# A change to a kernel

A Trainium2 kernel in raw Bass. Each change is traced through the code before it is run; then its result is given, and at the end why.

## The inputs

From the reference program:

~~~python
kernel_name = 'mk_early_fusion_d1_tok_img256_r4_7dc271'
~~~

The reference program's inputs, by name, type and shape:

~~~text
x: float32 [32, 64, 64, 3]
txt: float32 [32, 77, 64]
L0_tok_fc0_w: float32 [3, 64]
L0_tok_fc0_b: float32 [64]
L0_tok_w1r: float32 [4, 64, 64, 16, 16]
L0_tok_w1i: float32 [4, 64, 64, 16, 16]
L0_tok_w2r: float32 [4, 64, 64, 16, 16]
L0_tok_w2i: float32 [4, 64, 64, 16, 16]
L0_tok_pw_w: float32 [4, 64, 64]
L0_tok_pw_b: float32 [4, 64]
L0_tok_gamma: float32 [4, 64]
L0_tok_beta: float32 [4, 64]
L0_tok_fc1_w: float32 [64, 128]
L0_tok_fc1_b: float32 [128]
L0_tok_fc2_w: float32 [128, 1]
L0_tok_fc2_b: float32 [1]
L0_attn_Wqkv: float32 [64, 1536]
L0_attn_bqkv: float32 [1536]
L0_attn_W0: float32 [512, 64]
L0_attn_b0: float32 [64]
L0_ffn_gate_w: float32 [64, 16]
L0_ffn_gate_b: float32 [16]
L0_ffn_w1: float32 [16, 64, 128]
L0_ffn_w2: float32 [16, 64, 128]
L0_ffn_w3: float32 [16, 128, 64]
~~~

## The kernel

This version passes the check below. Parts that the changes do not touch are left out, as marked.

~~~python
import numpy as np
import concourse.bass as bass
from concourse import mybir
from contextlib import ExitStack
IMG, SIDE, CH, WIDTH, LAYERS = 32, 64, 3, 64, 4
M1, M2 = 16, 16
PAIRS = IMG // 2
PX = SIDE * SIDE
KY, KX = 2 * M1, M2
MODES = KY * KX
CHUNKS = 8
CM = MODES // CHUNKS
# ... lines 13 to 16 left out
TXT, D = 77, 64
SEQ = SIDE + TXT
TOK = IMG * SEQ
EPS = 1e-5
def dft_constants():
# ... lines 22 to 24 left out
    ident = np.eye(128)
# ... lines 26 to 43 left out
    rows = np.array([2 * (16 * h + i) + r for r in range(2) for h in range(2) for i in range(16)])
# ... lines 45 to 48 left out
    return np.concatenate(parts, axis=1).astype(np.float32)
NCONST = 128 + 128 + 128 + 256 + 128 + 256 + 128
NEARLY = 768
FR = 6
def build_fno(nc, small, x6, fc0, fc0T, fc0b, wmix, pwT, pwb, gamma, beta, consts, z_d, X_d, G_d, layers=LAYERS):
    f32, f32r = mybir.dt.float32, mybir.dt.float32r
    ALU, ACT, AX = mybir.AluOpType, mybir.ActivationFunctionType, mybir.AxisListType
    ctx = ExitStack()
    with ctx:
        def sb(name, shape, dt=f32):
            return ctx.enter_context(nc.sbuf_tensor(name, shape, dt))
        def sem(name):
            return ctx.enter_context(nc.semaphore(name))
        mem = sb("mem", [128, 16384 + 16384 + W_EARLY * 1024])
        cst = sb("cst", [128, NCONST])
# ... lines 64 to 66 left out
        P = [ctx.enter_context(nc.psum_tensor(f"P{i}", [128, 512], f32)) for i in range(8)]
        ident, f1r, f2r = cst[:, 0:128], cst[:, 128:256], cst[:, 256:384]
# ... lines 69 to 101 left out
        rstd, std = small[:, 14:15], small[:, 15:16]
# ... lines 103 to 105 left out
        S = {n: sem(n) for n in (
            "s_const", "w_loaded", "z_zero", "sp_phase", "s_zero", "s_w0", "s_parload",
            "a0_pe", "a0_ev", "a0_mx", "a0_re", "a0_im", "sgA", "sgD",
            "z_gelu", "pT1", "pF1", "pT2", "pF2", "pX", "eT1", "eF1", "eT2", "eF2", "eXd", "eXa",
            "pM", "eMd", "eMa",
            "pI1", "pT3", "pY", "eI1", "eT3", "eY", "eS", "z_gelu_c",
# ... lines 112 to 160 left out
        def over_steps(eng, body, last=PAIRS // 2 + 1):
# ... lines 162 to 295 left out
        def _(pe):
            pe.wait_ge(S["s_const"], 32)
            pe.wait_ge(S["x0_load"], 16)
            def tr(out, in_):
# ... lines 300 to 354 left out
            def inv(l, first):
# ... lines 356 to 362 left out
                def step(t, u, q):
# ... lines 364 to 372 left out
                    if a.ok and a.q % 2 == 0:
# ... lines 374 to 376 left out
                        for m in range(8):
                            for w in range(2):
                                image, half = image_half(l, a.q // 2, w)
# ... lines 380 to 384 left out
                    if a.ok:
# ... lines 386 to 391 left out
                        banks = P[4 + 2 * (a.q % 2):6 + 2 * (a.q % 2)]
# ... lines 393 to 407 left out
            def fwd(l):
                enter(pe, "pe", 2 * l + 1)
                b16, b32, b64, b128 = ((l - 1) * n for n in (16, 32, 64, 128))
                def step(t, u, q):
# ... lines 412 to 440 left out
                    if a.ok:
# ... lines 442 to 445 left out
                        for g in range(4):
                            for r in range(2):
                                rows = slice(r * 64, r * 64 + 64)
                                if l % 2 == 0:
                                    src = hTq[a.s % 2][rows, :].rearrange("p (i c) -> p i c", c=128)[:, :, g * 32:g * 32 + 32]
                                    out = P[2 + r][g * 32:g * 32 + 32, o:o + 256].rearrange("p (i c) -> p i c", c=32)
                                else:
                                    src = hTq[a.s % 2][rows, :].rearrange("p (i h c) -> p i h c", h=2, c=64)[:, :, :, g * 16:g * 16 + 16]
# ... lines 454 to 457 left out
                    if a.ok and a.q % 2 == 1:
# ... lines 459 to 462 left out
                        for r in range(2):
                            for j in range(4):
                                for c in range(2):
                                    rows, x = slice(c * 64, c * 64 + 64), j % 2 * 8
# ... lines 467 to 477 left out
        def _(act):
# ... lines 479 to 531 left out
            def fwd(l):
                enter(act, "act", 2 * l + 1)
                b16, b32, b64, b128 = ((l - 1) * n for n in (16, 32, 64, 128))
                def step(t, u, q):
# ... lines 536 to 540 left out
                    if a.ok and a.q % 2 == 1:
# ... lines 542 to 544 left out
                        order = "p (b c r h i) -> p r h c b i" if l % 2 == 0 else "p (b c r h i) -> p r c h b i"
# ... lines 546 to 549 left out
                    if a.ok and a.q == 0:
                        act.wait_ge(S["pF2"], b32 + a.pair * 2 + 2)
                        wait(act, "pX", b32 + a.pair * 2)
                        order = "p (k g c b) -> p c k g b" if l % 2 == 0 else "p (k c g b) -> p c k g b"
                        for c in range(2):
                            nc.scalar.activation(Xy.rearrange(order, k=8, g=4, c=2)[:, c],
                                                 P[5 + c][:, :].rearrange("p (b g k) -> p k g b", g=4, k=8), ACT.Copy).then_inc(S["eF2"], 1)
# ... lines 557 to 571 left out
        def _(dve):
            chained = [0]
            def link(ins):
                chained[0] += 1
                ins.then_inc(S["chain"], 1)
                dve.wait_ge(S["chain"], chained[0])
            dve.wait_ge(S["s_const"], 32)
            for n, (kind, g, h) in enumerate(A0):
# ... lines 580 to 582 left out
                if kind == "T1":
                    dst = hT[g % 2][:, h * 512:h * 512 + 512].rearrange("p (i c) -> p i c", c=128)[:, :, 0:96]
                    src = P[h][:, :].rearrange("p (i c) -> p i c", c=128)[:, :, 0:96]
                elif kind == "F1":
                    dst = A1[0][0:96, :].rearrange("p (k y) -> p y k", y=SIDE)[:, 16 * g:16 * g + 16]
                    src = P[3 + g % 2][0:96, :].rearrange("p (y k) -> p y k", k=2 * KX)
                elif kind == "T2":
                    dst = hT2[g % 2][:, 0:512].rearrange("p (i c) -> p i c", c=128)[:, :, 0:96]
                    src = P[g % 2][:, :].rearrange("p (i c) -> p i c", c=128)[:, :, 0:96]
                else:
                    for r in range(2):
                        dst = Xx.rearrange("p (r a x y) -> p r x a y", r=2, a=8, x=2)[:, r, g // 2, g % 2 * 4:g % 2 * 4 + 4]
                        src = P[3 + g % 2][0:96, 0:256].rearrange("p (x r y) -> p r x y", x=4, r=2)[:, r]
# ... lines 596 to 598 left out
                nc.vector.tensor_copy(dst, src).then_inc(S["a0_ev"], 1)
# ... lines 600 to 607 left out
            dve.wait_ge(S["a0_re"], PAIRS)
# ... lines 609 to 611 left out
            def mix(l):
# ... lines 613 to 617 left out
                def stage(s):
                    if s >= 3:
                        dve.wait_ge(S["pM"], l * 32 + 2 * s - 4)
                    nc.vector.tensor_scalar(operands(s)[0:64, 1], spectra(s)[64:128], -1.0, None, ALU.mult).then_inc(S["sgD"], 1)
# ... lines 622 to 625 left out
            def inv(l, first):
# ... lines 627 to 633 left out
                if first:
                    nc.vector.tensor_tensor(bias0, P[6][:, 0:1], pwb_c, ALU.add).then_inc(S["eStat"], 1)
# ... lines 636 to 657 left out
                link(nc.vector.tensor_tensor(e2, mv[:, 0:1], mv[:, 0:1], ALU.mult))
                nc.vector.tensor_tensor(st2[:, 1:2], mv[:, 1:2], e2, ALU.add).then_inc(S["sAggr"], 1)
                dve.wait_ge(S["pStat"], l + 2)
                link(nc.vector.tensor_copy(tmp, P[0][:, 0:2]))
                link(nc.vector.tensor_tensor(e2, tmp[:, 0:1], tmp[:, 0:1], ALU.mult))
                nc.vector.tensor_tensor(e2, tmp[:, 1:2], e2, ALU.subtract).then_inc(S["sVar"], 1)
                dve.wait_ge(S["sRstd"], l + 1)
                link(nc.vector.reciprocal(rstd, std))
                link(nc.vector.tensor_tensor(bsc, rstd, gam_c, ALU.mult))
                link(nc.vector.tensor_tensor(e2, tmp[:, 0:1], bsc, ALU.mult))
                link(nc.vector.tensor_tensor(bbi, bet_c, e2, ALU.subtract))
                leave(dve, "dve")
            def fwd(l):
                enter(dve, "dve", 2 * l + 1)
                b16, b32, b64, b128 = ((l - 1) * n for n in (16, 32, 64, 128))
                def step(t, u, q):
# ... lines 674 to 686 left out
                    if a.ok and a.q == 0:
                        dve.wait_ge(S["pX"], b32 + a.pair * 2 + 1)
                        for h in range(2):
                            for r in range(2):
                                last = nc.vector.tensor_copy(spectrum(r, h * PAIRS + a.pair, 0), spectrum_bank(h, r))
                        last.then_inc(S["eXd"], 1)
                over_steps(dve, step, PAIRS // 2 + 2)
            mix(0)
            inv(0, True)
            for l in range(1, layers):
                fwd(l)
                mix(l)
                inv(l, False)
ROWS = 96
PER = TOK // ROWS
HEADS = 8
HP = HEADS // 2
THIRD = TOK // 3
# ... lines 705 to 716 stand in the diff
def build_head(nc, bsc, bbi, z_d, H_d, txt, fc1, fc1b, fc2, fc2b):
    f32 = mybir.dt.float32
    ALU, ACT = mybir.AluOpType, mybir.ActivationFunctionType
    ctx = ExitStack()
    with ctx:
        sb = lambda name, shape, dt=f32: ctx.enter_context(nc.sbuf_tensor(name, shape, dt))
        sem = lambda name: ctx.enter_context(nc.semaphore(name))
        ZS, GS, HS = 3, 8, 3
        zbuf = sb("hz", [128, ZS, 4096])
        g = sb("hg", [128, GS, 1024])
        f1 = sb("hf1", [128, 128])
        fz = sb("hfz", [128, 63])
        bia = sb("hb", [128, 2])
        ob = sb("hob", [128, 2, 512])
        PH = [ctx.enter_context(nc.psum_tensor(f"HP{i}", [128, 1024], f32)) for i in range(HS)]
        PO = [ctx.enter_context(nc.psum_tensor(f"HO{i}", [128, 512], f32)) for i in range(2)]
        zeroed, params, text = sem("h_zeroed"), sem("h_params"), sem("h_text")
        z_in = [[sem(f"h_z{u}{q}") for q in range(4)] for u in range(ZS)]
        h_ready, hid_done, g_ready, out_done, ob_ready = (sem("h_" + n) for n in ("ready", "hid_done", "g_ready", "out_done", "ob_ready"))
        stored = [sem(f"h_stored{u}") for u in range(2)]
# ... lines 737 to 740 left out
        def _(sp):
            sp.dma_start(H_d[:, PX:], txt).then_inc(text, 16)
            sp.dma_start(bia[:, 0:1], fc1b).then_inc(params, 16)
            sp.dma_start(bia[:, 1:2], fc2b.broadcast_to([128, 1])).then_inc(params, 16)
# ... lines 745 to 748 left out
            for p in range(PAIRS + ZS + 1):
                if p < PAIRS:
# ... lines 751 to 755 left out
                if d >= 0:
                    sp.wait_ge(ob_ready, d + 1)
                    for o in range(2):
                        for h in range(2):
                            j = 2 * o + h
                            dst = H_d[h * PAIRS + d, 0:PX].rearrange("(q o n) -> o q n", o=2, n=512)[o]
                            sp.dma_start(dst, ob[32 * j:32 * j + 4, d % 2, :]).then_inc(stored[d % 2], 16)
# ... lines 763 to 769 left out
        def _(act):
            act.wait_ge(params, 80)
            for w in range(HALVES + 1):
                if w < HALVES:
# ... lines 774 to 777 left out
                    nc.scalar.activation(z, z, ACT.Gelu, bias=bbi, scale=bsc).then_inc(h_ready, 1)
                for n in range(4 * (w - 1), 4 * w):
# ... lines 780 to 784 left out
                    nc.scalar.activation(g[:, n % GS, :], PH[n % HS][:, :], ACT.Gelu, bias=bia[:, 0:1]).then_inc(g_ready, 1)
        @block.tensor
        def _(pe):
# ... lines 788 to 798 left out
            for n in range(STEPS_HEAD):
# ... lines 800 to 804 left out
                for h in range(2):
                    r = slice(h * 64, h * 64 + 64)
# ... lines 807 to 813 left out
        def _(dve):
            dve.wait_ge(params, 80)
            for p in range(PAIRS):
                dve.wait_ge(out_done, p * 4 + 4)
                if p >= 2:
                    dve.wait_ge(stored[p % 2], (p // 2) * 64)
                nc.vector.tensor_scalar(ob[:, p % 2, :], PO[p % 2][:, :], bia[:, 1:2], None, ALU.add).then_inc(ob_ready, 1)
def layernorm(nc, ALU, AX, link, dve, act_sqrt, H, xn, stat, n=PER):
    mean, var, rstd = stat[:, 0:n], stat[:, n:2 * n], stat[:, 2 * n:3 * n]
    Hv = H.rearrange("p (j d) -> p j d", d=D)
    first, second = xn[:, :, 0:D], xn[:, :, D:2 * D]
    def over_d(x):
        return x.rearrange("p (j o) -> p j o", o=1).broadcast_to([ROWS, n, D])
    link(nc.vector.tensor_reduce(mean, Hv, axis=AX.X, op=ALU.add))
    link(nc.vector.tensor_scalar(mean, mean, 1.0 / D, None, ALU.mult))
    link(nc.vector.tensor_tensor(first, Hv, over_d(mean), ALU.subtract))
    link(nc.vector.tensor_tensor(second, first, first, ALU.mult))
    link(nc.vector.tensor_reduce(var, second, axis=AX.X, op=ALU.add))
    act_sqrt(var, rstd)
    link(nc.vector.reciprocal(rstd, rstd))
# ... lines 834 to 956 stand in the diff
                js = range(g * 8, min(g * 8 + 8, PER))
                for j in js:
                    last = nc.tensor.matmul(P[2 + g % 2][0:96, (j - g * 8) * D:(j - g * 8) * D + D], oT[:, j:j + 1 + PER * 95:PER], ident[0:D, 0:D], start=True, stop=True, is_transpose=True)
# ... lines 960 to 994 stand in the diff
            def link(ins):
                chained[0] += 1
                ins.then_inc(S["chain"], 1)
# ... lines 998 to 1051 stand in the diff
                h = H[:, g * 512:g * 512 + k * D]
                nc.vector.tensor_tensor(h, P[2 + g % 2][0:96, 0:k * D], h, ALU.add).then_inc(S["done"], 1)
def build_moe(nc, H, out, dT_d, gate, gateb, w12, w3, aconst):
    f32 = mybir.dt.float32
    ALU, ACT, AX = mybir.AluOpType, mybir.ActivationFunctionType, mybir.AxisListType
    ctx = ExitStack()
    with ctx:
        sb = lambda name, shape, dt=f32: ctx.enter_context(nc.sbuf_tensor(name, shape, dt))
        sem = lambda name: ctx.enter_context(nc.semaphore(name))
        TILE, EP, LAG = 4 * ROWS, EXPERTS // 2, 2
        TILES = (PER + 3) // 4
        STEPS = TILES * EP
        def js(t):
            return min(4, PER - 4 * t)
        cst = sb("mc", [96, NACONST])
        order, ident = cst[:, PER + 128:PER + 128 + EXPERTS], cst[:, PER + 128 + EXPERTS:]
        fold = sb("mfold", [128, D])
        xT = sb("mxT", [128, TOK])
        w1s, w3s = sb("mw1", [128, EP, 2 * HID]), sb("mw3", [128, EXPERTS, D])
        gs = sb("mg", [128, EXPERTS])
        scr = sb("mscr", [96, 7 * PER * EXPERTS])
        xn = sb("mxn", [96, PER, 128])
        disp = sb("mdisp", [96, PER * EXPERTS])
        dTs = sb("mdT", [128, 6, 96])
        dB = sb("mdB", [128, 2, EP // 2, TILE])
        dx = sb("mdx", [128, 3, TILE])
        s1 = sb("ms1", [128, 2, 2, TILE])
        hid = sb("mhid", [128, 3, 2, TILE])
        acc = sb("macc", [128, 2, TILE])
        stat = sb("mst", [96, 3 * PER + 1])
        small = sb("msm", [96, 4 * PER])
        gb = sb("mgb", [96, EXPERTS])
        HP2 = [ctx.enter_context(nc.psum_tensor(f"MH{i}", [128, 2, 512], f32)) for i in range(3)]
        MA = ctx.enter_context(nc.psum_tensor("MA", [128, 512], f32))
        MO = ctx.enter_context(nc.psum_tensor("MO", [128, 512], f32))
        S = {n: sem("m_" + n) for n in ("par", "chain", "var", "rstd", "xn", "tr", "xTd", "xTa", "lg", "lgd", "rt", "dt", "dte", "dst", "h1", "h2", "silu", "dx", "prod", "acc", "accd", "ot", "fin", "st")}
        dbs = [sem(f"m_db{u}") for u in range(2)]
        block = ctx.enter_context(nc.Block())
        def bank(i):
            return HP2[i // 2][:, i % 2, :]
        def store_tile(sp, t):
            sp.wait_ge(S["fin"], t + 1)
            o = slice(t * 256, t * 256 + js(t) * D)
# ... lines 1095 to 1101 stand in the diff
                sp.dma_start(w1s[r], w12.rearrange("d (c e) m -> e d c m", e=2)[e]).then_inc(S["par"], 16)
                sp.dma_start(fold[r, :], aconst[0:64, PER + 128 + EXPERTS:PER + 128 + EXPERTS + 64]).then_inc(S["par"], 16)
            sp.dma_start(w3s[:, :, :], w3).then_inc(S["par"], 16)
            sp.dma_start(gb[:, :], gateb.broadcast_to([96, EXPERTS])).then_inc(S["par"], 16)
            sp.wait_ge(S["dte"], 2)
            for g in range(6):
                k = min(8, PER - 8 * g)
                sp.dma_start(dT_d.rearrange("e (j p) -> j e p", p=96)[8 * g:8 * g + k], dTs[0:16 * k, g, :]).then_inc(S["dst"], 16)
            sp.wait_ge(S["dst"], 96)
            d_v = dT_d.rearrange("(c e) n -> e c n", e=2)
            for n in range(2 * TILES):
                t, c, k = n // 2, n % 2 * 4, js(n // 2) * 96
                if n >= 2:
                    sp.wait_ge(S["dx"], 4 * (n - 1))
                for e in range(2):
                    src = d_v[e, c:c + 4, t * TILE:t * TILE + k].rearrange("(o c) n -> o c n", o=1).broadcast_to([64, 4, k])
                    sp.dma_start(dB[e * 64:e * 64 + 64, n % 2, :, 0:k], src).then_inc(dbs[n % 2], 16)
                if n % 2 == 1 and t >= 2:
                    store_tile(sp, t - 2)
            for t in range(TILES - 2, TILES):
                store_tile(sp, t)
            sp.wait_ge(S["st"], 16 * TILES)
        @block.gpsimd
        def _(pool):
            pool.wait_ge(S["xTd"], 6)
            pool.wait_ge(S["xTa"], 6)
            for s in range(STEPS):
# ... lines 1129 to 1134 left out
                nc.gpsimd.tensor_tensor(dx[:, s % 3, 0:k], xT[:, t * TILE:t * TILE + k], dB[:, n % 2, c % 4, 0:k], ALU.mult).then_inc(S["dx"], 1)
        @block.tensor
        def _(pe):
            pe.wait_ge(S["par"], 144)
            pe.wait_ge(S["xn"], 1)
            for g in range(TILES):
                if g >= 4:
                    pe.wait_ge(S["xTd" if g % 2 == 0 else "xTa"], (g - 4) // 2 + 1)
                for i in range(js(g)):
                    last = nc.tensor.matmul(bank(g % 4)[:, i * 96:i * 96 + 96], xn[:, 4 * g + i, :], ident[:, 0:96], start=True, stop=True, is_transpose=True)
                last.then_inc(S["tr"], 1)
            pe.wait_ge(S["xTd"], 6)
            pe.wait_ge(S["xTa"], 6)
            for i in range(24):
                for e in range(2):
                    j, r = 24 * e + i, slice(e * 64, e * 64 + 64)
                    if j < PER:
                        last = nc.tensor.matmul(bank(4 + e)[0:96, i * 16:i * 16 + 16], xT[r, j * 96:j * 96 + 96], gs[r, :], start=True, stop=True)
# ... lines 1153 to 1160 left out
            def output(t):
# ... lines 1162 to 1166 left out
                last.then_inc(S["ot"], 1)
# ... lines 1168 to 1198 left out
        def _(act):
            act.wait_ge(S["var"], 1)
            nc.scalar.activation(stat[:, 2 * PER:3 * PER], stat[:, PER:2 * PER], ACT.Sqrt, bias=stat[:, 3 * PER:3 * PER + 1], scale=1.0 / D).then_inc(S["rstd"], 1)
            for g in range(1, TILES, 2):
                k = js(g) * 96
                act.wait_ge(S["tr"], g + 1)
                nc.scalar.activation(xT[:, g * TILE:g * TILE + k], bank(g % 4)[:, 0:k], ACT.Copy).then_inc(S["xTa"], 1)
            act.wait_ge(S["lgd"], 1)
            lg = scr[:, 0:PER * EXPERTS]
            nc.scalar.activation(lg, lg, ACT.Exp).then_inc(S["lgd"], 1)
            act.wait_ge(S["dt"], 2)
            nc.scalar.activation(dTs[:, 3:6, :], bank(1)[:, 0:288].rearrange("p (g n) -> p g n", n=96), ACT.Copy).then_inc(S["dte"], 1)
            def whole(t):
                act.wait_ge(S["acc"], (t + 1) * EP)
                if t >= 2:
                    act.wait_ge(S["ot"], t - 1)
                nc.scalar.activation(acc[:, t % 2, 0:js(t) * 96], MA[:, 0:js(t) * 96], ACT.Copy).then_inc(S["accd"], 1)
# ... lines 1216 to 1226 left out
        def _(dve):
            chained = [0]
            def link(ins):
                chained[0] += 1
                ins.then_inc(S["chain"], 1)
                dve.wait_ge(S["chain"], chained[0])
            link(nc.vector.memset(stat[:, 3 * PER:], EPS))
            def act_sqrt(var, rstd):
                nc.vector.nop().then_inc(S["var"], 1)
                dve.wait_ge(S["rstd"], 1)
            layernorm(nc, ALU, AX, link, dve, act_sqrt, H, xn[:, :, :], stat).then_inc(S["xn"], 1)
            for g in range(0, TILES, 2):
                k = js(g) * 96
                dve.wait_ge(S["tr"], g + 1)
                nc.vector.tensor_copy(xT[:, g * TILE:g * TILE + k], bank(g % 4)[:, 0:k]).then_inc(S["xTd"], 1)
# ... lines 1242 to 1249 left out
            dve.wait_ge(S["par"], 144)
# ... lines 1251 to 1254 left out
            nc.vector.tensor_tensor(lg, lg, over_e(cols[0]), ALU.subtract).then_inc(S["lgd"], 1)
# ... lines 1256 to 1290 left out
def build(nc, a, out):
# ... lines 1292 to 1295 left out
    H_d = nc.dram_tensor("H_d", (IMG, SEQ * D), f32).ap()
    dT_d = nc.dram_tensor("dT_d", (EXPERTS, TOK), f32).ap()
    with ExitStack() as ctx:
        small = ctx.enter_context(nc.sbuf_tensor("small", [128, 64], f32))
        build_fno(nc, small, a["x6"], a["fc0"], a["fc0T"], a["fc0b"], a["wmix"], a["pwT"], a["pwb"], a["gamma"], a["beta"], a["consts"], z_d, X_d, G_d)
        build_head(nc, small[:, 12:13], small[:, 13:14], z_d, H_d, a["txt"], a["fc1"], a["fc1b"], a["fc2"], a["fc2b"])
        H = ctx.enter_context(nc.sbuf_tensor("H", [ROWS, PER * D], f32))
        build_attention(nc, H[:, :], H_d, a["wqkv"], a["bqkv"], a["w0"], a["b0"], a["aconst"])
        build_moe(nc, H[:, :], out, dT_d, a["gate"], a["gateb"], a["w12"], a["w3"], a["aconst"])
def kernel(**inputs):
# ... lines 1306 to 1314 left out
    wqkv = f["attn_Wqkv"].reshape(D, 3, D, HEADS).transpose(0, 1, 3, 2)
    bqkv = f["attn_bqkv"].reshape(3, D, HEADS).transpose(2, 1, 0).reshape(HP, 128, 3).transpose(1, 2, 0)
# ... lines 1317 to 1344 left out
~~~

## The check

Each version is built for the chip and then run in the instruction-level simulator with its race detector on. The run must end, and the outputs must be finite and agree with the reference within bounds. A version can fail by a data race, a semaphore race, a deadlock, NaN or inf, wrong values, a read of memory that it has not written, or a refusal by the build. The simulator fills memory that was never written with NaN and refuses most reads of bytes that still belong to an earlier tile.

## Change 1, to the kernel above

~~~diff
--- before.py
+++ after.py
@@ -705,12 +705,11 @@
 NT = 376
 EXPERTS, HID = 16, 128
 def attention_constants():
-    h, t = np.arange(96) // 48, np.arange(96) % 48
-    mask = (t[:, None] == np.arange(PER)[None]) * 1.0
-    spread = (h[:, None] == (np.arange(128) // 64)[None]) * 1.0
-    order = np.tile(np.arange(EXPERTS, dtype=np.float64), (96, 1))
-    ident = np.eye(128)[0:96]
-    return np.concatenate([mask, spread, order, ident], axis=1).astype(np.float32)
+    p = np.arange(128)
+    heads = (p[:, None] // 64 == np.arange(2)[None]) * 1.0
+    fill = np.zeros((128, PER + 128 - 2))
+    order = np.tile(np.arange(EXPERTS, dtype=np.float64), (128, 1))
+    return np.concatenate([heads, fill, order, np.eye(128)], axis=1).astype(np.float32)
 NACONST = PER + 128 + EXPERTS + 128
 HALVES = 2 * PAIRS
 STEPS_HEAD = 8 * PAIRS
@@ -834,123 +833,155 @@
     link(nc.vector.tensor_tensor(first, first, over_d(rstd), ALU.mult))
     return nc.vector.tensor_copy(second, first)
 def build_attention(nc, H, H_d, wqkv, bqkv, w0, b0, aconst):
-    f32, f32r = mybir.dt.float32, mybir.dt.float32r
+    f32 = mybir.dt.float32
     ALU, ACT, AX = mybir.AluOpType, mybir.ActivationFunctionType, mybir.AxisListType
     ctx = ExitStack()
     with ctx:
         sb = lambda name, shape, dt=f32: ctx.enter_context(nc.sbuf_tensor(name, shape, dt))
         sem = lambda name: ctx.enter_context(nc.semaphore(name))
-        cst = sb("ac", [96, NACONST])
-        mask, spread, ident = cst[:, 0:PER], cst[:, PER:PER + 128], cst[:, PER + 128 + EXPERTS:]
-        xT = sb("axT", [128, TOK], f32r)
-        whi, wlo = sb("awh", [128, 12, 128], f32r), sb("awl", [128, 12, 128], f32r)
-        bias = sb("ab", [128, 24])
-        VT = sb("aV", [128, HP, TOK])
-        QT = sb("aQ", [128, TOK])
-        KZ = sb("aKZ", [128, ROWS, 2, 48])
-        KZv = KZ[:, :, :, :].rearrange("p (b s) h c -> p b s h c", s=3)
-        w0s, b0s = sb("aw0", [128, HP, D]), sb("ab0", [D, 1])
-        E = sb("aE", [96, 2, 3 * SEQ + 3])
-        nmax, sums = sb("am", [96, ROWS]), sb("as", [96, ROWS])
+        NG, GB, GT, COLS = 16, 8, 8 * SEQ, 20
+        cst = sb("ac", [128, NACONST])
+        heads, ident = cst[:, 0:2], cst[:, PER + 128 + EXPERTS:]
+        xT = sb("axT", [128, TOK])
+        wq = sb("awq", [128, 12, 128])
+        bias = sb("ab", [128, 12])
+        Q, K, QK = (sb("a" + n, [128, 2, GT + 32]) for n in ("Q", "K", "QK"))
+        V = sb("aV", [128, 2, HP, GT])
+        w0s, b0s = sb("aw0", [128, HP, D]), sb("ab0", [128, 1])
+        nmax, sums, sd, ea, aw = (sb("a" + n, [128, 2, COLS]) for n in ("nm", "su", "sd", "ea", "aw"))
+        oT = sb("aoT", [D, TOK])
+        xn = sb("axn", [96, PER, 128])
         stat = sb("ast", [96, 3 * PER + 1])
-        wraw = QT[:, 0:12 * 128].rearrange("p (c m) -> p c m", c=12)
-        xn = VT[0:96, 0:2, :].rearrange("p a n -> p (a n)")[:, 0:PER * 128].rearrange("p (j d) -> p j d", d=128)
-        Dg = sb("aD", [96, ROWS, PER])
-        oT = QT[0:D, :]
-        TILES = [(b, min(b + 9, ROWS)) for b in range(0, ROWS, 9)]
-        NTI = len(TILES)
         P = [ctx.enter_context(nc.psum_tensor(f"AP{i}", [128, 512], f32)) for i in range(8)]
-        S = {n: sem("at_" + n) for n in ("h", "par", "chain", "var", "rstd", "xn", "tr", "xT", "zero", "qkv", "evA", "evD", "sc", "max", "exp", "diag", "norm", "sp", "av", "o", "oA", "ot", "done", "whi", "wready")}
+        S = {n: sem("at_" + n) for n in ("h", "par", "zero", "chain", "lnA", "lnS", "lnV", "lnR", "lnX", "xn", "tr", "xTd", "xTa",
+                                         "qkv", "ev", "sc", "max", "exp", "qk", "sd", "t1", "ea", "aw", "sp", "av", "o", "oA", "ot", "done")}
         block = ctx.enter_context(nc.Block())
-        EV = HP * 36 // 2
-        def groups(hp):
-            for x in (1, 0, 2):
-                for s in range(3):
-                    for r in range(4):
-                        yield x, s, r
-        def tile_at(b, lag):
-            i = (b - lag) // 3
-            return i if (b - lag) % 3 == 0 and 0 <= i < NTI else None
-        def dests(hp, x, s, r):
-            if x == 0:
-                yield slice(0, 128), QT[:, :].rearrange("p (r s) -> p s r", s=3)[:, s, r * NT:r * NT + NT]
-            elif x == 1:
-                for h in range(2):
-                    o = slice(h * 64, h * 64 + 64)
-                    yield o, KZv[o, r * 8:r * 8 + 8, s, h, 0:PER]
-            else:
-                yield slice(0, 128), VT[:, hp, :].rearrange("p (b s i) -> p b s i", s=3, i=PER)[:, r * 8:r * 8 + 8, s]
-        def tiled(tile, x):
-            return tile if x == 0 else tile.rearrange("p (b i) -> p b i", i=PER)
+        CHUNKS_J = [(k, min(k + 12, PER)) for k in range(0, PER, 12)]
+        UNITS = [(0, 1, 2), (3, 4), (5, 6), (7, 8)]
+        ROUNDS = [(0, 1, 2), (3, 4, 5), (6, 7), (0, 1)]
+        TILES = [(0, 3), (3, 6), (6, 8)]
+        def output_at(g):
+            r, i = (g - 6) // HP, (g - 6) % HP
+            return (r, i) if 0 <= r < PAIRS // HP and i < 2 else None
+        def outputs_before(g):
+            return sum(output_at(t) is not None for t in range(g + 3))
+        def column(rho, k, h):
+            return (16 if rho == 3 else 2 * ROUNDS[rho][0]) + 2 * k + h
+        def over_d(x, n):
+            return x.rearrange("p (j o) -> p j o", o=1).broadcast_to([ROWS, n, D])
         @block.sync
         def _(sp):
             sp.dma_start(H, H_d.rearrange("i n -> (i n)").rearrange("(p n) -> p n", p=ROWS)).then_inc(S["h"], 16)
             sp.dma_start(cst[:, :], aconst).then_inc(S["par"], 16)
             for h in range(2):
-                sp.dma_start(wraw[h * 64:h * 64 + 64], wqkv).then_inc(S["par"], 16)
-            sp.dma_start(bias[:, 0:12], bqkv).then_inc(S["par"], 16)
+                sp.dma_start(wq[h * 64:h * 64 + 64], wqkv).then_inc(S["par"], 16)
+                sp.dma_start(b0s[h * 64:h * 64 + 64, :], b0).then_inc(S["par"], 16)
+            sp.dma_start(bias[:, :], bqkv).then_inc(S["par"], 16)
             sp.dma_start(w0s[:, :, :], w0).then_inc(S["par"], 16)
-            sp.dma_start(b0s[:, :], b0).then_inc(S["par"], 16)
         @block.gpsimd
         def _(pool):
-            pool.wait_ge(S["par"], 96)
-            nc.gpsimd.tensor_copy(whi[:, :, :], wraw).then_inc(S["whi"], 1)
-            pool.wait_ge(S["whi"], 1)
-            nc.gpsimd.tensor_tensor(wlo[:, :, :], wraw, whi[:, :, :], ALU.subtract).then_inc(S["wready"], 1)
-            nc.gpsimd.memset(KZ[:, :, :, :], 0.0).then_inc(S["zero"], 1)
-            for hp in range(HP):
-                if hp:
-                    pool.wait_ge(S["sp"], hp * NTI)
-                for b in range(IMG):
-                    pool.wait_ge(S["exp"], hp * ROWS + b * 3 + 3)
-                    own = E[:, b % 2, :].rearrange("p (k n) -> p k n", k=3)[:, :, 0:3 * PER - 2:3]
-                    nc.gpsimd.tensor_tensor(Dg[:, b * 3:b * 3 + 3, :], own, mask.rearrange("p (o c) -> p o c", o=1).broadcast_to([96, 3, PER]), ALU.mult).then_inc(S["diag"], 1)
+            for x in (K, QK):
+                for u in range(2):
+                    nc.gpsimd.memset(x[:, u, GT:], 0.0).then_inc(S["zero"], 1)
+            for g in range(NG):
+                pool.wait_ge(S["ev"], 9 * g + 6)
+                if g >= 2:
+                    pool.wait_ge(S["sd"], g - 1)
+                nc.gpsimd.tensor_tensor(QK[:, g % 2, 0:GT], Q[:, g % 2, 0:GT], K[:, g % 2, 0:GT], ALU.mult).then_inc(S["qk"], 1)
         @block.tensor
         def _(pe):
-            pe.wait_ge(S["par"], 96)
-            pe.wait_ge(S["xn"], 1)
+            pe.wait_ge(S["par"], 112)
             for j in range(PER):
-                if j >= 8 and j % 4 == 0:
-                    pe.wait_ge(S["xT"], j // 4 - 1)
-                last = nc.tensor.matmul(P[(j // 4) % 2][:, (j % 4) * 96:(j % 4) * 96 + 96], xn[:, j, :], ident[:, 0:96], start=True, stop=True, is_transpose=True)
+                if j % 12 == 0:
+                    pe.wait_ge(S["xn"], j // 12 + 1)
+                n = j // 4
+                if j % 4 == 0 and n >= 4:
+                    pe.wait_ge(S["xTd" if n % 2 == 0 else "xTa"], (n - 4) // 2 + 1)
+                last = nc.tensor.matmul(P[n % 4][:, (j % 4) * 96:(j % 4) * 96 + 96], xn[:, j, :], ident[0:96, 0:96], start=True, stop=True, is_transpose=True)
                 if j % 4 == 3 or j == PER - 1:
                     last.then_inc(S["tr"], 1)
-            pe.wait_ge(S["xT"], 12)
-            pe.wait_ge(S["wready"], 2)
-            n = 0
-            for hp in range(HP):
-                for x, s, r in groups(hp):
-                    if n >= 6:
-                        pe.wait_ge(S["evA" if n % 2 == 0 else "evD"], n // 2 - 2)
-                    rows = xT[:, x * THIRD + r * NT:x * THIRD + r * NT + NT]
-                    nc.tensor.matmul(P[n % 6][:, 0:NT], whi[:, s * HP + hp, :], rows, start=True, stop=False)
-                    nc.tensor.matmul(P[n % 6][:, 0:NT], wlo[:, s * HP + hp, :], rows, start=False, stop=True).then_inc(S["qkv"], 1)
-                    n += 1
-                pe.wait_ge(S["evA"], hp * 18 + 18)
-                pe.wait_ge(S["evD"], hp * 18 + 18)
-                for b in range(IMG + 6):
-                    m = hp * IMG + b
-                    if b < IMG:
-                        if m >= 4:
-                            pe.wait_ge(S["exp"], (m - 4) * 3 + 3)
-                        for k in range(3):
-                            last = nc.tensor.matmul(P[2 + m % 4][0:96, k * SEQ:k * SEQ + SEQ], KZ[:, b * 3 + k, :, :].rearrange("p h c -> p (h c)"), QT[:, b * SEQ:b * SEQ + SEQ], start=True, stop=True)
-                        last.then_inc(S["sc"], 1)
-                    i = tile_at(b, 6)
-                    if i is not None:
-                        (lo, hi), m = TILES[i], hp * NTI + i
-                        pe.wait_ge(S["norm"], m + 1)
-                        if m >= 2:
-                            pe.wait_ge(S["av"], m - 1)
-                        nc.tensor.matmul(P[6 + m % 2][:, 0:(hi - lo) * PER], spread, Dg[:, lo:hi, :].rearrange("p b c -> p (b c)"), start=True, stop=True).then_inc(S["sp"], 1)
-            for i, (lo, hi) in enumerate(TILES):
-                pe.wait_ge(S["av"], (HP - 1) * NTI + i + 1)
-                if i >= 2:
-                    pe.wait_ge(S["oA"], i - 1)
+            pe.wait_ge(S["xTd"], 6)
+            pe.wait_ge(S["xTa"], 6)
+            pe.wait_ge(S["zero"], 4)
+            def scores(g, rho):
+                if rho == 0:
+                    pe.wait_ge(S["ev"], 9 * g + 6)
+                n = 4 * g + rho
+                if n >= 2:
+                    pe.wait_ge(S["exp"], 2 * n - 2)
+                banks = P[2 + rho % 2 * 2:4 + rho % 2 * 2]
+                for k, b in enumerate(ROUNDS[rho]):
+                    o = slice(k * SEQ, k * SEQ + SEQ)
+                    for j in range(4 if rho == 3 else 1):
+                        t = (4 * b + j if rho == 3 else b) * SEQ
+                        for h in range(2):
+                            r = slice(h * 64, h * 64 + 64)
+                            if rho == 3:
+                                out, keys = banks[h][32 * j:32 * j + 32, o], K[r, g % 2, t + 128:t + 160]
+                            else:
+                                out, keys = banks[h][:, o], K[r, g % 2, t:t + 128]
+                            last = nc.tensor.matmul(out, keys, Q[r, g % 2, t:t + SEQ], start=True, stop=True)
+                last.then_inc(S["sc"], 1)
+            def project(g, rho):
+                r, hp = g // HP, g % HP
+                for u in UNITS[rho]:
+                    n = 9 * g + u
+                    if n >= 2:
+                        pe.wait_ge(S["ev"], n - 1)
+                    half, t = slice(n % 2 * 64, n % 2 * 64 + 64), u // 3 * THIRD + r * NT
+                    nc.tensor.matmul(P[n % 2][:, 0:NT], wq[half, u % 3 * HP + hp, :], xT[half, t:t + NT], start=True, stop=True).then_inc(S["qkv"], 1)
+            def own_scores(g, rho):
+                if rho == 0:
+                    pe.wait_ge(S["qk"], g + 1)
+                    if g >= 2:
+                        pe.wait_ge(S["t1"], g - 1)
+                o = g % 2 * COLS
+                for b in (2 * rho, 2 * rho + 1):
+                    last = nc.tensor.matmul(P[7][:, o + 2 * b:o + 2 * b + 2], QK[:, g % 2, b * SEQ:b * SEQ + 128], heads, start=True, stop=True)
+                if rho == 3:
+                    for b in range(GB):
+                        j, c, t = 32 * (b % 4), o + 16 + b // 4 * 2, b * SEQ + 128
+                        last = nc.tensor.matmul(P[7][j:j + 32, c:c + 2], QK[:, g % 2, t:t + 32], heads, start=True, stop=True)
+                    last.then_inc(S["sd"], 1)
+            def spread(g, i):
+                n = 3 * g + i
+                if i == 0:
+                    pe.wait_ge(S["aw"], g + 1)
+                if n:
+                    pe.wait_ge(S["av"], n)
+                if i == 0 and g:
+                    pe.wait_ge(S["oA"], outputs_before(g))
+                for b in range(*TILES[i]):
+                    o = (b - TILES[i][0]) * SEQ
+                    for h in range(2):
+                        w = slice(h * 64, h * 64 + 64)
+                        nc.tensor.matmul(P[6][w, o:o + 128], aw[:, g % 2, 2 * b + h:2 * b + h + 1].broadcast_to([128, D]), ident, start=True, stop=True)
+                    for h in range(2):
+                        w, c, j = slice(h * 64, h * 64 + 64), 16 + b // 4 * 2 + h, 32 * (b % 4)
+                        last = nc.tensor.matmul(P[6][w, o + 128:o + SEQ], aw[:, g % 2, c:c + 1].broadcast_to([128, D]), ident[:, j:j + 13], start=True, stop=True)
+                last.then_inc(S["sp"], 1)
+            def outputs(r, i):
+                pe.wait_ge(S["av"], min(3 * (4 * r + 4 + i), 3 * NG))
+                if i:
+                    pe.wait_ge(S["oA"], 2 * r + 1)
+                tiles = TILES[0:2] if i == 0 else TILES[2:3]
                 for hp in range(HP):
-                    last = nc.tensor.matmul(P[i % 2][0:D, 0:(hi - lo) * PER], w0s[:, hp, :], VT[:, hp, lo * PER:hi * PER], start=hp == 0, stop=hp == HP - 1)
+                    for w, (lo, hi) in enumerate(tiles):
+                        last = nc.tensor.matmul(P[6][w * 64:w * 64 + 64, 0:(hi - lo) * SEQ], w0s[:, hp, :], V[:, r % 2, hp, lo * SEQ:hi * SEQ], start=hp == 0, stop=hp == HP - 1)
                 last.then_inc(S["o"], 1)
-            pe.wait_ge(S["oA"], NTI)
+            for g in range(NG + 4):
+                for rho in range(4):
+                    if 0 <= g - 1 < NG:
+                        scores(g - 1, rho)
+                    if g < NG:
+                        project(g, rho)
+                    if 0 <= g - 1 < NG:
+                        own_scores(g - 1, rho)
+                    if rho == 0 and output_at(g) is not None:
+                        outputs(*output_at(g))
+                    if rho and 0 <= g - 2 < NG:
+                        spread(g - 2, rho - 1)
+            pe.wait_ge(S["oA"], 8)
             for g in range(6):
                 if g >= 2:
                     pe.wait_ge(S["done"], g - 1)
@@ -960,35 +991,50 @@
                 last.then_inc(S["ot"], 1)
         @block.scalar
         def _(act):
-            act.wait_ge(S["var"], 1)
-            nc.scalar.activation(stat[:, 2 * PER:3 * PER], stat[:, PER:2 * PER], ACT.Sqrt, bias=stat[:, 3 * PER:3 * PER + 1], scale=1.0 / D).then_inc(S["rstd"], 1)
-            act.wait_ge(S["wready"], 2)
-            n = 0
-            for hp in range(HP):
-                for x, s, r in groups(hp):
-                    if n % 2 == 0:
-                        act.wait_ge(S["qkv"], n + 1)
-                        if n % 36 == 0:
-                            act.wait_ge(S["zero"], 1)
-                            if hp:
-                                act.wait_ge(S["sc"], hp * IMG)
-                        c = s * HP + hp + (12 if x == 0 else 0)
-                        for rows, dst in dests(hp, x, s, r):
-                            last = nc.scalar.activation(dst, tiled(P[n % 6][rows, 0:NT], x), ACT.Identity, bias=bias[rows, c:c + 1], scale=0.125 if x == 0 else 1.0)
-                        last.then_inc(S["evA"], 1)
-                    n += 1
-                for b in range(IMG):
-                    m = hp * IMG + b
-                    act.wait_ge(S["max"], m + 1)
-                    if m >= 2:
-                        act.wait_ge(S["diag"], m - 1)
-                    for k in range(3):
-                        c = b * 3 + k
-                        nc.scalar.activation(E[:, b % 2, k * SEQ:k * SEQ + SEQ], P[2 + m % 4][0:96, k * SEQ:k * SEQ + SEQ], ACT.Exp, bias=nmax[:, c:c + 1], accum_out=sums[:, c:c + 1]).then_inc(S["exp"], 1)
-            for i, (lo, hi) in enumerate(TILES):
-                act.wait_ge(S["o"], i + 1)
-                dst = oT.rearrange("d (b i s) -> d b s i", i=PER, s=3)[:, lo // 3:hi // 3]
-                nc.scalar.activation(dst, P[i % 2][0:D, 0:(hi - lo) * PER].rearrange("d (b s i) -> d b s i", s=3, i=PER), ACT.Identity, bias=b0s[:, :]).then_inc(S["oA"], 1)
+            for k in range(len(CHUNKS_J) + 2):
+                if 0 <= k < len(CHUNKS_J):
+                    lo, hi = CHUNKS_J[k]
+                    act.wait_ge(S["lnA"], k + 1)
+                    nc.scalar.activation(xn[:, lo:hi, D:2 * D], xn[:, lo:hi, 0:D], ACT.Square).then_inc(S["lnS"], 1)
+                if 0 <= k - 1 < len(CHUNKS_J):
+                    lo, hi = CHUNKS_J[k - 1]
+                    act.wait_ge(S["lnV"], k)
+                    nc.scalar.activation(stat[:, 2 * PER + lo:2 * PER + hi], stat[:, PER + lo:PER + hi], ACT.Sqrt, bias=stat[:, 3 * PER:3 * PER + 1], scale=1.0 / D).then_inc(S["lnR"], 1)
+                if 0 <= k - 2 < len(CHUNKS_J):
+                    lo, hi = CHUNKS_J[k - 2]
+                    act.wait_ge(S["lnX"], k - 1)
+                    nc.scalar.activation(xn[:, lo:hi, D:2 * D], xn[:, lo:hi, 0:D], ACT.Copy).then_inc(S["xn"], 1)
+            for n in range(1, 12, 2):
+                k = min(4, PER - 4 * n)
+                act.wait_ge(S["tr"], n + 1)
+                nc.scalar.activation(xT[:, :].rearrange("d (p j) -> d j p", j=PER)[:, 4 * n:4 * n + k], P[n % 4][:, 0:k * 96].rearrange("d (j p) -> d j p", p=96), ACT.Copy).then_inc(S["xTa"], 1)
+            act.wait_ge(S["par"], 112)
+            def sums_of(g, rho):
+                for h in range(2):
+                    act.wait_ge(S["max"], 8 * g + 2 * rho + h + 1)
+                    bank = P[2 + rho % 2 * 2 + h]
+                    for k in range(len(ROUNDS[rho])):
+                        c = column(rho, k, h)
+                        last = nc.scalar.activation(bank[:, k * SEQ:k * SEQ + SEQ], bank[:, k * SEQ:k * SEQ + SEQ], ACT.Exp, bias=nmax[:, g % 2, c:c + 1], accum_out=sums[:, g % 2, c:c + 1])
+                    last.then_inc(S["exp"], 1)
+            for g in range(NG + 4):
+                for rho in range(4):
+                    if 0 <= g - 1 < NG:
+                        if rho == 0 and g >= 3:
+                            act.wait_ge(S["aw"], g - 2)
+                        sums_of(g - 1, rho)
+                    if rho == 0:
+                        if 0 <= g - 2 < NG:
+                            act.wait_ge(S["t1"], g - 1)
+                            nc.scalar.activation(ea[:, g % 2, :], sd[:, g % 2, :], ACT.Exp).then_inc(S["ea"], 1)
+                        if output_at(g) is not None:
+                            r, i = output_at(g)
+                            act.wait_ge(S["o"], 2 * r + i + 1)
+                            for w, (lo, hi) in enumerate(TILES[0:2] if i == 0 else TILES[2:3]):
+                                dst = oT[:, :].rearrange("d (b i s) -> d b s i", i=PER, s=3)[:, r * GB + lo:r * GB + hi]
+                                o = slice(w * 64, w * 64 + 64)
+                                last = nc.scalar.activation(dst, P[6][o, 0:(hi - lo) * SEQ].rearrange("d (b s i) -> d b s i", s=3, i=PER), ACT.Identity, bias=b0s[o, :])
+                            last.then_inc(S["oA"], 1)
         @block.vector
         def _(dve):
             chained = [0]
@@ -998,54 +1044,70 @@
                 dve.wait_ge(S["chain"], chained[0])
             dve.wait_ge(S["h"], 16)
             link(nc.vector.memset(stat[:, 3 * PER:], EPS))
-            def act_sqrt(var, rstd):
-                nc.vector.nop().then_inc(S["var"], 1)
-                dve.wait_ge(S["rstd"], 1)
-            layernorm(nc, ALU, AX, link, dve, act_sqrt, H, xn, stat).then_inc(S["xn"], 1)
-            dve.wait_ge(S["par"], 96)
-            link(nc.vector.tensor_scalar(bias[:, 12:24], bias[:, 0:12], 0.125, None, ALU.mult))
-            nc.vector.nop().then_inc(S["wready"], 1)
-            xv = xT[:, :].rearrange("d (p j) -> d j p", j=PER)
-            for g in range(12):
-                dve.wait_ge(S["tr"], g + 1)
-                k = min(4, PER - 4 * g)
-                src = P[g % 2][:, 0:k * 96].rearrange("d (j p) -> d j p", p=96)
-                link(nc.vector.tensor_copy(xv[:, 4 * g:4 * g + k], src))
-                nc.vector.tensor_tensor(xv[64:128, 4 * g:4 * g + k], src[64:128], xv[64:128, 4 * g:4 * g + k], ALU.subtract).then_inc(S["xT"], 1)
-            n = 0
-            for hp in range(HP):
-                for x, s, r in groups(hp):
-                    if n % 2 == 1:
-                        dve.wait_ge(S["qkv"], n + 1)
-                        if n % 36 == 1:
-                            dve.wait_ge(S["zero"], 1)
-                            if hp:
-                                dve.wait_ge(S["sc"], hp * IMG)
-                        c = s * HP + hp
-                        for rows, dst in dests(hp, x, s, r):
-                            last = nc.vector.tensor_scalar(dst, tiled(P[n % 6][rows, 0:NT], x), bias[rows, c:c + 1], 0.125 if x == 0 else 1.0, ALU.add, ALU.mult)
-                        last.then_inc(S["evD"], 1)
-                    n += 1
-                for b in range(IMG + 6):
-                    m = hp * IMG + b
-                    if b < IMG:
-                        dve.wait_ge(S["sc"], m + 1)
-                        nc.vector.tensor_reduce(nmax[:, b * 3:b * 3 + 3], P[2 + m % 4][0:96, 0:3 * SEQ].rearrange("p (k n) -> p k n", k=3), axis=AX.X, op=ALU.max, negate=True).then_inc(S["max"], 1)
-                    i = tile_at(b, 5)
-                    if i is not None:
-                        lo, hi = TILES[i]
-                        dve.wait_ge(S["exp"], hp * ROWS + hi)
-                        link(nc.vector.reciprocal(sums[:, lo:hi], sums[:, lo:hi]))
-                        dve.wait_ge(S["diag"], hp * IMG + hi // 3)
-                        dd = Dg[:, lo:hi, :]
-                        nc.vector.tensor_tensor(dd, dd, sums[:, lo:hi].rearrange("p (b o) -> p b o", o=1).broadcast_to([96, hi - lo, PER]), ALU.mult).then_inc(S["norm"], 1)
-                    i = tile_at(b, 7)
-                    if i is not None:
-                        (lo, hi), m = TILES[i], hp * NTI + i
-                        dve.wait_ge(S["evA"], (hp + 1) * 18)
-                        dve.wait_ge(S["sp"], m + 1)
-                        v = VT[:, hp, lo * PER:hi * PER]
-                        nc.vector.tensor_tensor(v, P[6 + m % 2][:, 0:(hi - lo) * PER], v, ALU.mult).then_inc(S["av"], 1)
+            for k in range(len(CHUNKS_J) + 2):
+                if k < len(CHUNKS_J):
+                    lo, hi = CHUNKS_J[k]
+                    Hv, mean = H.rearrange("p (j d) -> p j d", d=D)[:, lo:hi], stat[:, lo:hi]
+                    link(nc.vector.tensor_reduce(mean, Hv, axis=AX.X, op=ALU.add))
+                    link(nc.vector.tensor_scalar(mean, mean, 1.0 / D, None, ALU.mult))
+                    nc.vector.tensor_tensor(xn[:, lo:hi, 0:D], Hv, over_d(mean, hi - lo), ALU.subtract).then_inc(S["lnA"], 1)
+                if 0 <= k - 1 < len(CHUNKS_J):
+                    lo, hi = CHUNKS_J[k - 1]
+                    dve.wait_ge(S["lnS"], k)
+                    nc.vector.tensor_reduce(stat[:, PER + lo:PER + hi], xn[:, lo:hi, D:2 * D], axis=AX.X, op=ALU.add).then_inc(S["lnV"], 1)
+                if 0 <= k - 2 < len(CHUNKS_J):
+                    lo, hi = CHUNKS_J[k - 2]
+                    rstd = stat[:, 2 * PER + lo:2 * PER + hi]
+                    dve.wait_ge(S["lnR"], k - 1)
+                    dve.wait_ge(S["lnA"], k - 1)
+                    link(nc.vector.reciprocal(rstd, rstd))
+                    nc.vector.tensor_tensor(xn[:, lo:hi, 0:D], xn[:, lo:hi, 0:D], over_d(rstd, hi - lo), ALU.mult).then_inc(S["lnX"], 1)
+            for n in range(0, 12, 2):
+                dve.wait_ge(S["tr"], n + 1)
+                nc.vector.tensor_copy(xT[:, :].rearrange("d (p j) -> d j p", j=PER)[:, 4 * n:4 * n + 4], P[n % 4][:, 0:384].rearrange("d (j p) -> d j p", p=96)).then_inc(S["xTd"], 1)
+            dve.wait_ge(S["par"], 112)
+            def evict(g, rho):
+                r, hp = g // HP, g % HP
+                if rho == 0 and g >= 2:
+                    dve.wait_ge(S["sc"], 4 * g - 4)
+                    dve.wait_ge(S["qk"], g - 1)
+                if rho == 2 and r >= 2:
+                    dve.wait_ge(S["o"], 2 * r - 2)
+                for u in UNITS[rho]:
+                    x, s = u // 3, u % 3
+                    c = s * HP + hp
+                    dst = V[:, r % 2, hp, :] if x == 2 else (Q, K)[x][:, g % 2, 0:GT]
+                    dst = dst.rearrange("p (b n) -> p b n", n=SEQ)[:, :, s * PER:s * PER + PER]
+                    dve.wait_ge(S["qkv"], 9 * g + u + 1)
+                    nc.vector.tensor_scalar(dst, P[(9 * g + u) % 2][:, 0:NT].rearrange("p (b i) -> p b i", i=PER), bias[:, c:c + 1], 0.125 if x == 0 else 1.0, ALU.add, ALU.mult).then_inc(S["ev"], 1)
+            def maxima(g, rho):
+                dve.wait_ge(S["sc"], 4 * g + rho + 1)
+                n, c = len(ROUNDS[rho]), column(rho, 0, 0)
+                for h in range(2):
+                    dst = nmax[:, g % 2, c:c + 2 * n].rearrange("p (k h) -> p h k", h=2)[:, h]
+                    nc.vector.tensor_reduce(dst, P[2 + rho % 2 * 2 + h][:, 0:n * SEQ].rearrange("p (k n) -> p k n", n=SEQ), axis=AX.X, op=ALU.max, negate=True).then_inc(S["max"], 1)
+            for g in range(NG + 4):
+                for rho in range(4):
+                    if rho == 0 and 0 <= g - 2 < NG:
+                        dve.wait_ge(S["sd"], g - 1)
+                        dve.wait_ge(S["max"], 8 * (g - 1))
+                        link(nc.vector.tensor_tensor(sd[:, g % 2, :], P[7][:, g % 2 * COLS:g % 2 * COLS + COLS], nmax[:, g % 2, :], ALU.add))
+                        nc.vector.tensor_scalar(sd[:, g % 2, :], sd[:, g % 2, :], 0.0, None, ALU.min).then_inc(S["t1"], 1)
+                        dve.wait_ge(S["exp"], 8 * (g - 1))
+                        link(nc.vector.reciprocal(sums[:, g % 2, :], sums[:, g % 2, :]))
+                    if 0 <= g - 1 < NG:
+                        maxima(g - 1, rho)
+                    if g < NG:
+                        evict(g, rho)
+                    if rho == 0 and 0 <= g - 2 < NG:
+                        dve.wait_ge(S["ea"], g - 1)
+                        nc.vector.tensor_tensor(aw[:, g % 2, :], ea[:, g % 2, :], sums[:, g % 2, :], ALU.mult).then_inc(S["aw"], 1)
+                    if rho and 0 <= g - 2 < NG:
+                        m, (lo, hi) = g - 2, TILES[rho - 1]
+                        dve.wait_ge(S["sp"], 3 * m + rho)
+                        dve.wait_ge(S["ev"], 9 * m + 9)
+                        v = V[:, m // HP % 2, m % HP, lo * SEQ:hi * SEQ]
+                        nc.vector.tensor_tensor(v, P[6][:, 0:(hi - lo) * SEQ], v, ALU.mult).then_inc(S["av"], 1)
             for g in range(6):
                 dve.wait_ge(S["ot"], g + 1)
                 k = min(8, PER - g * 8)
@@ -1095,7 +1157,7 @@
             sp.dma_start(out.rearrange("i n -> (i n)").rearrange("(p n) -> p n", p=ROWS)[:, o], H[:, o]).then_inc(S["st"], 16)
         @block.sync
         def _(sp):
-            sp.dma_start(cst[:, :], aconst).then_inc(S["par"], 16)
+            sp.dma_start(cst[:, :], aconst[0:96]).then_inc(S["par"], 16)
             for e in range(2):
                 r = slice(e * 64, e * 64 + 64)
                 sp.dma_start(gs[r, :], gate).then_inc(S["par"], 16)
~~~

### Trace

1. Hunks.
- Hunk 1: `aconst` becomes 128 rows (`heads`, zero fill, `order`, identity), width still 319.
- Hunk 2: new buffers `Q`, `K`, `QK` [128,2,1160], `V`, `oT`, `xn`; new PE loop over P0..P7.
- Hunk 3: ACT gets chunked layernorm, in-place Exp in P2..P5, Exp of `sd`, output eviction from P6.
- Hunk 4: DVE gets chunked layernorm, `evict`, `maxima`, reads of P7 and P6.
- Hunk 5: MoE loads `aconst[0:96]`.

Constants: SEQ=141, TOK=4512, PER=47, THIRD=1504, GT=1128, NT=376.

2. Space per partition, bytes: xT 18048, wq 6144, Q/K/QK 27840, V 36096, oT 18048, xn 24064, H 12032, the rest about 4000. About 146 KB, which fits. `par`: cst, 2 wq, 2 b0s, bias, w0s make 7 DMAs, 112, matching the waits. MoE `order` and `ident` keep their column offsets; closed.

3. Layernorm chunks (0,12),(12,24),(24,36),(36,47). Square waits `lnA`, variance waits `lnS`, Sqrt waits `lnV`, scaling waits `lnR`, Copy waits `lnX`. Does the Copy overwrite squares before the reduce? It follows `lnX`, which follows `lnR` and `lnV`, so no. EPS is linked before `lnA`. Transpose groups n=0..11 use P[n%4]; group n>=4 waits for eviction of n-4. DVE takes even n (4 tokens each), ACT odd n, last k=3. Each count ends at 6, as PE expects.

4. `project`: unit n writes P[n%2] after `ev >= n-1`, the eviction of n-2. Bank 0 always uses rows 0:64 and bank 1 rows 64:128, so different row tiles never share a bank. PE order at step 1, rho 0: scores(0,0) waits `ev >= 6`, which DVE reached at step 0. No cycle.

5. `scores`: n=4g+rho waits `exp >= 2n-2`, both Exp groups of round n-2, the earlier user of those banks. Those waited on `max`. ACT half h waits `max >= 8g+2rho+h+1`; DVE then reduces the other bank, so no collision. Round 3: t=(4b+j)*141, last t=987, keys 1115:1147, inside 1160, padding zeroed under `zero >= 4`. All 128 partitions of both 141-column slices are written.

6. `nmax[g%2]` overwrite by maxima(g+2) at DVE step g+3: readers were ACT sums_of(g) and the DVE add at step g+2, which is linked, and `exp >= 8(g+1)` was waited then. `sums` overwrite waits `aw >= g-2`; at step 3 sums_of(2) waits for aw of group 0. `sd` rewrite for group 2 at step 4 follows the `ea >= 1` wait at step 2. `aw` rewrite at step 4 follows `sp >= 3` waited at step 2. All closed.

7. P6 between `spread` and `outputs`. `output_at` is set at g=6,7,10,11,14,15,18,19. outputs(0,0) at step 6 waits `av >= 12`, but spread(3,·) ran at step 5, giving av=12; fine. outputs(0,1) at step 7 waits `av >= 15`, the last multiply of group 4 from step 6. spread(4,0) at step 6 waits `oA >= outputs_before(4)`, range(7), which is 1. spread(5,0): range(8), 2. outputs(3,0) at step 18: min(48,48). Two accumulation groups in P6 use partitions 0:64 and 64:128, different quadrants, so `start` flags stay independent. `V[r%2]` reuse: evict at r=2 (step 8, rho 2) waits `o >= 2`, reached at step 7. Closed.

8. P7. `own_scores(g, rho)` writes columns `o = g%2*20` of P7 on all 128 partitions. DVE reads `P[7][:, g % 2 * COLS: ...]` at step g+2, rho 0, after `sd >= g+1`. By hand:
- PE step 1: own_scores(0, 0..3) writes columns 0:20, `sd`=1 at rho 3.
- DVE step 2, rho 0: waits `sd >= 1`, `max >= 8`, reads P7 columns 0:20, then increments `t1` to 1.
- PE step 2, rho 0: own_scores(1,0) writes P7 columns 20:24. Its waits are `qk >= 2` and, only `if g >= 2`, `t1 >= g-1`. For g=1 there is no `t1` wait.

Does an earlier wait order this write after the DVE read? In PE step 2, rho 0, scores(1,0) waits `ev >= 15`, reached by evict(1,2) at DVE step 1 (units 5,6 give 16), and `exp >= 6` (n=4), from sums_of(0,2) at step 1. project(2,0) covers n=18,19,20 and waits `ev >= 17`, `18`, `19`. `ev`=18 is the end of evict(1,3); `ev`=19 is unit 18, evicted in evict(2,0) at DVE step 2, rho 0. On DVE that eviction comes after the linked P7 read: `link` makes DVE wait on `chain` for the add to complete before going on. So PE's wait `ev >= 19` before unit 20 precedes own_scores(1,0) in PE order, and the P7 read is complete. The suspicion closes through that chain.

The same holds at step g: unit 9g+2 waits `ev >= 9g+1`, after the read of group g-2. At step 16, `g < NG` is false and project is skipped. own_scores(15,0) then waits `qk >= 16` and `t1 >= 14`. The DVE read at step 16 is of group 14 and raises `t1` to 15; `t1 >= 14` only covers group 13, read at step 15. Other waits: scores(15,0) waits `ev >= 141`, from step 15, and `exp >= 118` (n=60), which is sums_of(14,2) at step 15. `qk >= 16` follows `ev >= 141` and `sd >= 14`. None passes through DVE step 16. So PE writes P7 columns 20:24 (group 15, odd) while DVE may read columns 0:20 (group 14), same bank, all quadrants. The other direction: DVE's read waits `sd >= 15`, incremented before this write. Nothing orders the pair.

The Trainium skill, page "PSUM — Partial Sum Buffer", states that two engines on one bank and quadrant collide even at disjoint columns. The window is real: after scores(14,3), DVE runs maxima(14,3), evict(15,3) and an `av` multiply before the read, while PE reaches own_scores(15,0) after spread(13,2) and six matmuls.

9. Remaining places. The final loop writes P2/P3 after `oA >= 8`, which follows all `av` and hence all `exp`. Operands: ACT writes fp32 in place in PSUM; the DVE add has one PSUM input; Pool touches only SBUF. `heads` as rhs with 2 columns and a step-0 broadcast `aw` as lhsT: the Trainium skill does not say whether the broadcast is accepted. Row tiles in `scores`: h=0 and h=1 go to different banks. In ACT's output eviction, input partitions 64:128 map to `oT` 0:64 with bias at 64:128. Values: query positions on partitions, softmax columns mirror `column`; with `keys` stationary the rows are keys and the max runs over Q, as in the old version where `KZ` was stationary. The diagonal is `sd`; token order b*141+s*47+i is used for both Q and K, and `oT` undoes it. No mismatch found.

10. Weighing. Steps 2 to 7 close, and P7 is guarded for steps 2 to 15 by the `ev` wait inside `project`. At step 16 that guard is gone, and the PE write of own_scores(15,0) and the DVE read for group 14 share bank 7 unordered. The bytes are disjoint, so the report depends on bank-level tracking. A build refusal over the broadcast operand is possible but not shown by printed lines. The forecast is a PSUM bank conflict, a data race.

Verdict before the run: it fails with a data race (chance of passing: 30 in 100).

### Result

The version failed with a data race.

~~~text
PsumBankConflict: PSUM bank conflict (core 0): DVE READ(AP7) and the earlier PE WRITE(AP7) both use PSUM bank 7, partitions 0-31, and nothing orders them: the earlier instruction is PE instruction #18049 and engine DVE is only synchronized with PE instructions through #18041.
Prior Instruction I-32798 :  PE Matmult out=[dt.float32@AP7_set+22:[[512, 128], [1, 2]]] in=[dt.float32@ac_set:[[319, 128], [1, 2]], dt.float32@aQK_set+1301:[[2320, 128], [1, 128]]] start_tensor_calc=True stop_tensor_calc=True tile_size=(128, 128) tile_position=(0, 0) 
Current Instruction I-34374 : DVE TensorTensor wait:S[at_max]>=120 out=[dt.float32@asd_set:[[40, 128], [1, 20]]] in=[dt.float32@AP7_set:[[512, 128], [1, 20]], dt.float32@anm_set:[[40, 128], [1, 20]]] op=AluOpType.add  update:S[at_chain]++1
  Fil
~~~

## Trying a fix

Step 8 found this fault. The message's write `AP7_set+22` is `own_scores(15, 0)` at `b` = 1 (20 + 2); the DVE add, waiting for `at_max` 120 = 8 × 15, reads group 14. The wait for `t1` must cover the preceding group, hence `t1 >= g`.

~~~diff
--- before.py
+++ after.py
@@ -934,6 +934,6 @@
                 if rho == 0:
                     pe.wait_ge(S["qk"], g + 1)
-                    if g >= 2:
-                        pe.wait_ge(S["t1"], g - 1)
+                    if g:
+                        pe.wait_ge(S["t1"], g)
                 o = g % 2 * COLS
                 for b in (2 * rho, 2 * rho + 1):
~~~

`t1` reaches `g` only after the linked P7 read of group `g - 1`, so every later write to P7 follows it, also at step 16. The new risk is a cycle: that read needs `sd >= g` and `max >= 8g`, both served by work before PE step `g + 1`, so none forms. P6 and P2 to P5 keep their own waits in the last steps; wrong values could still have been hidden. Chance of passing: 87 in 100.

The patched version passed the check.

The run confirms that this wait removes the conflict, and that no second fault showed in the simulator; the patched version was not run on a chip. The patch cures the fault. At steps 2 to 15 `project` already ordered the read, so the overlap given up is that of `own_scores(15, 0)` and the PE work behind it with the group 14 read and clamp. The printed code shows no other place to mend.

## Why change 1 failed

The Trainium skill, "PSUM — Partial Sum Buffer", gives the rule: two engines may not use one bank and quadrant at once, even at disjoint columns. Before the change the two slots of the spread tiles had a bank each, `P[6 + m % 2]`, so `av >= m - 1` was enough there. The new own scores keep both slots in `P[7]`, where `t1 >= g - 1` covers only the earlier read of the same slot. On a chip an overlap raises error status 1004 and can give wrong read data, by that page (not run).

The trace in hindsight. Step 8 decided it: it found the guard that `project` gives, the step at which it falls away, and the pair that the message then named.

One phrase of step 9 is false: it puts query positions on partitions. `keys` is the stationary operand and `Q` the moving one, so key positions lie on partitions, as the next clause of that step says. The forecast does not rest on it.

Two doubts are settled. The build accepted the broadcast `aw` operand, and the patched version met the reference in the simulator; the chip was not run. Step 9's reading of the softmax direction rested on comparison with the old code, without the reference.

To carry over. Where two slots of a double buffer share one PSUM bank and quadrant, check that each write is also ordered against every read of the other slot by another engine. Where that order comes only from a wait in another pipeline stage, run the tail trips in which that stage is skipped.
